# A change to a kernel

A Trainium2 kernel in raw Bass. Each change is traced through the code before it is run; then its result is given, and at the end why.

## The inputs

From the reference program:

~~~python
kernel_name = 'mk_metaformer_d1_conv_nhwc256_r4_3808c6'
~~~

The reference program's inputs, by name, type and shape:

~~~text
x: float32 [4, 32, 32, 64]
L0_conv_ln_g: float32 [64]
L0_conv_ln_b: float32 [64]
L0_conv_in_proj_w: float32 [256, 64]
L0_conv_conv_w: float32 [128, 4]
L0_conv_conv_b: float32 [128]
L0_conv_x_proj_w: float32 [36, 128]
L0_conv_dt_proj_w: float32 [128, 4]
L0_conv_dt_proj_b: float32 [128]
L0_conv_A_log: float32 [128, 16]
L0_conv_D: float32 [128]
L0_conv_out_proj_w: float32 [64, 128]
L0_conv_proj_w: float32 [64, 64]
L0_conv_proj_b: float32 [64]
L0_conv_skip_scale: float32 [1]
L0_ffn_gate_w: float32 [64, 8]
L0_ffn_gate_b: float32 [8]
L0_ffn_w1: float32 [8, 64, 256]
L0_ffn_b1: float32 [8, 256]
L0_ffn_w2: float32 [8, 256, 64]
L0_ffn_b2: float32 [8, 64]
~~~

## The kernel

This version passes the check below. Parts that the changes do not touch are left out, as marked.

~~~python
from contextlib import ExitStack
import concourse.bass as bass
from concourse import mybir
ALU = mybir.AluOpType
ACT = mybir.ActivationFunctionType
AX = mybir.AxisListType.X
F32 = mybir.dt.float32
BF16 = mybir.dt.bfloat16
I32 = mybir.dt.int32
P = 128
B, H, W, C = 4, 32, 32, 64
L = H * W
T = L // P
DI = 2 * C
N = 16
R = 4
TAPS = 4
HALF = 512
E, F = 8, 256
CAP = (B * L * 5 // 4 + E - 1) // E
ET = CAP // P
LN_C_EPS, LN_EPS = 1e-6, 1e-5
R_ONE, R_RES, R_PRB, R_ID, ROW = C, C + 1, 2 * C + 1, 2 * C + 2, 2 * C + 3
NOWHERE = 1 << 20
SENT = 16 * (T + 1)
class Chain:
    def __init__(self, eng, sem, turn, steps):
        self.eng, self.sem, self.base, self.steps, self.n = eng, sem, turn * steps, steps, 0
    def __call__(self, ins):
        self.n += 1
        assert self.n <= self.steps
        ins.then_inc(self.sem, 1)
        self.eng.wait_ge(self.sem, self.base + self.n)
    def end(self):
        assert self.n == self.steps, (self.n, self.steps)
def metaformer_layer(nc, x, ln_g, ln_b, in_proj_w, conv_w, conv_b, x_proj_w, dt_proj_w, dt_proj_b, A_log,
# ... lines 37 to 41 left out
    with ExitStack() as ctx:
        def sb(name, shape, dt=F32):
            return ctx.enter_context(nc.sbuf_tensor(name, shape, dt))
        def sem(name):
            return ctx.enter_context(nc.semaphore(name))
        Bp = ctx.enter_context(nc.psum_tensor("Bp", [P, L], F32))
        Cp = ctx.enter_context(nc.psum_tensor("Cp", [P, L], F32))
        Yp = ctx.enter_context(nc.psum_tensor("Yp", [P, L], F32))
        M0 = ctx.enter_context(nc.psum_tensor("M0", [P, HALF], F32))
        M1 = ctx.enter_context(nc.psum_tensor("M1", [P, HALF], F32))
        ident = sb("ident", [P, P])
        sel1 = sb("sel1", [96, 2 * N], BF16)
        sel = sb("sel", [96, 2 * N, P], BF16)
# ... lines 55 to 66 left out
        gcol = sb("gcol", [C, 1])
        bcol = sb("bcol", [C, 1])
        cw = sb("cw", [P, TAPS])
        cb = sb("cb", [P, 1])
        xbc = sb("xbc", [2 * N, P])
        xdt = sb("xdt", [R, P])
        dtw = sb("dtw", [P, R])
        dtb = sb("dtb", [P, 1])
        alog = sb("alog", [P, N])
        aneg = sb("aneg", [P, N])
        Dcol = sb("Dcol", [P, 1])
        wo = sb("wo", [C, P])
        pw = sb("pw", [C, C])
        pb = sb("pb", [1, C])
        last1 = sb("last1", [1, C + 1])
        gfold = sb("gfold", [C, C + 1])
        skcol = sb("skcol", [C, 1])
        skipI = sb("skipI", [C, C])
        gw = sb("gw", [C + 1, E])
        w1s = sb("w1s", [C, E, F])
        w2s = sb("w2s", [P, E, 2, C])
        b1r = sb("b1r", [2 * E, P])
        b1c = sb("b1c", [P, 2 * E])
        b2s = sb("b2s", [P, E, C])
        tapA = sb("tapA", [P, P])
        tapB = sb("tapB", [P, P])
        wzT = sb("wzT", [C, P])
        bcT = sb("bcT", [P, 2 * N])
        identb = sb("identb", [P, P], BF16)
        dtwT = sb("dtwT", [R, P])
        woT = sb("woT", [P, C])
        pwT = sb("pwT", [C, C])
        wdt = sb("wdt", [P, P])
        PW = sb("PW", [C + 1, C])
        xs_in = sb("xs_in", [P, B, T, C])
        u = sb("u", [P, B, L])
        sz = sb("sz", [P, B, L])
        delta = sb("delta", [P, L])
        du = sb("du", [P, B, L])
        parts = sb("parts", [96, B, L], BF16)
        fs = sb("fs", [P, 6, B * T])
        fz = sb("fz", [P, B, T, C])
        skx = fz
        zt = sb("zt", [P, T, C + 1])
        xnT = sb("xnT", [P, L + 3])
        rest = sb("rest", [P, T, 2 * N])
        bc = sb("bc", [P, T, 3, 2 * N], BF16)
        big = sb("big", [P, L], mybir.dt.uint8)
        tabs = sb("tabs", [P, L])
# ... lines 116 to 122 stand in the diff
        yt_free = yt
        bs = sb("bs", [P, 28, T])
# ... lines 125 to 128 left out
        rows = sb("rows", [P, T, ROW])
# ... lines 130 to 134 left out
        before = sb("before", [P, E, T + 1], BF16)
# ... lines 136 to 138 left out
        def within(buf, start, *dims):
            size = 1
            for d in dims:
                size *= d
            flat = buf[:, :, :].rearrange("p a l -> p (a l)")[:, start:start + size]
            names = "abcd"[:len(dims)]
            if len(dims) == 1:
                return flat
            return flat.rearrange(f"p ({' '.join(names)}) -> p {' '.join(names)}",
                                  **{k: d for k, d in zip(names[1:], dims[1:])})
        wi = within(dA, 0, 2, C)
# ... lines 150 to 171 stand in the diff
        (b_yt, b_yg, b_op, b_y2, b_sum, b_xm, b_sq, b_var, b_n2, b_tr, b_n2T, b_pr, b_t1, b_sum3, b_xm3, b_sq3,
         b_var3, b_h3, b_tr3, b_h3T, b_gate, b_ld, b_ex, b_oh, b_pos, b_idx, b_pool, b_dve, b_dve2, b_dve3, b_sent) = map(sem, (
             "b_yt b_yg b_op b_y2 b_sum b_xm b_sq b_var b_n2 b_tr b_n2T b_pr b_t1 b_sum3 b_xm3 b_sq3 "
             "b_var3 b_h3 b_tr3 b_h3T b_gate b_ld b_ex b_oh b_pos b_idx b_pool b_dve b_dve2 b_dve3 b_sent").split())
# ... lines 176 to 183 stand in the diff
            return buf[:, bass.ds(b, 1), q * HALF:(q + 1) * HALF].rearrange("p b l -> p (b l)")
        def at_tiles(buf, b):
            return buf[:, bass.ds(b, 1), :, :].rearrange("p b t c -> p (b t) c")
        def over(col, n):
            return col.unsqueeze(2).broadcast_to([P, col.shape[1], n])
        def first(b):
# ... lines 190 to 205 stand in the diff
                             (wo[:, :], out_proj_w), (pw[:, :], proj_w), (pb[:, :], proj_b.unsqueeze(0)),
                             (skcol[:, :], skip_scale.unsqueeze(0).broadcast_to([C, 1])),
                             (b1r[:, :], b1.rearrange("e (h f) -> (e h) f", h=2))):
                sp.dma_start(dst, src).then_inc(w_in, 16)
            sp.dma_start(xs_in[:, 1:B], x_dram[1:B].rearrange("b p t c -> p b t c")).then_inc(x_rest, 16)
# ... lines 211 to 223 left out
        def _(pool):
# ... lines 225 to 268 left out
            def input_norm(k, b0, b1):
                c, m = slice(b0 * T, b1 * T), (b1 - b0) * T
                z, xin = (buf[:, b0:b1].rearrange("p b t c -> p (b t) c") for buf in (fz, xs_in))
                pool.wait_ge(n_sum, k + 1)
                po.tensor_tensor(fs[:, 1, c], fs[:, 0, c], invC[:, 0:m], ALU.mult).then_inc(n_mean, 1)
                pool.wait_ge(n_mean, k + 1)
                po.tensor_tensor(z, xin, over(fs[:, 1, c], C), ALU.subtract).then_inc(n_xm, 1)
                pool.wait_ge(n_var, k + 1)
                link = Chain(pool, n_rstd, k, 3)
                link(po.tensor_tensor(fs[:, 3, c], fs[:, 2, c], in_scale[:, 0:m], ALU.mult))
                link(po.tensor_tensor(fs[:, 4, c], fs[:, 3, c], in_eps[:, 0:m], ALU.add))
                link(po.tensor_tensor(fs[:, 5, c], fs[:, 4, c], mhalf[:, 0:m], ALU.pow))
                link.end()
                po.tensor_tensor(z, z, over(fs[:, 5, c], C), ALU.mult).then_inc(n_z, 1)
            def scan(s, n):
                j = n // 2
                pool.wait_ge(s_ccp, 8 * s + j + 1)
# ... lines 286 to 292 stand in the diff
                    pool.wait_ge(f_ln, f + 1)
                    po.tensor_tensor(yt_free[:, :], te[:, :], yt_free[:, :], ALU.subtract).then_inc(f_lost, 1)
                    pool.wait_ge(f_lost, f + 1)
                    po.tensor_tensor(tabs[:, :], tabs[:, :], yt_free[:, :], ALU.add).then_inc(f_corr, 1)
            def back(g, n):
                if n in (3, 8):
# ... lines 299 to 302 left out
                    link(po.tensor_tensor(bs[:, o + 1, :], bs[:, o, :], invC[:, 0:T], ALU.mult))
                    src = (y2[:, :, :], rows[:, :, R_RES:R_RES + C])[k]
# ... lines 305 to 311 stand in the diff
                    link = links[k]
                    rstd(link, bs, o + 2, o + 3)
                    link.end()
# ... lines 315 to 328 stand in the diff
            links = [None, None]
            last_slot = po.to_reg(E * CAP - 1)
# ... lines 331 to 333 left out
            def step(s, has_front, has_back):
# ... lines 335 to 356 left out
            for i in range(3):
                pool.wait_ge(e_out[i], 16 * ET * len(range(i, E, 3)))
        @block.scalar
        def _(act):
            ac = nc.scalar
            def act_set():
                ac.preload_act_table_set("natural_log_exp_and_others")
# ... lines 364 to 394 stand in the diff
                    act.drain()
# ... lines 396 to 402 stand in the diff
                    ac.activation(yt_free[:, :], yt_free[:, :], ACT.Copy, bias=-1.0).then_inc(f_ln, 1)
                if n == 14:
                    act.wait_ge(f_btr, f + 1)
                    ac.activation(at(parts, f), M0b[0:96, :], ACT.Copy).then_inc(f_parts, 1)
            def decay(s, n):
                if not (first(s) and n < 3):
                    act.wait_ge(s_scan, 16 * s + n - 2)
                ac.activation(dA[:, n % 3, :], delta[:, :], ACT.Exp, scale=aneg[:, n:n + 1]).then_inc(s_dA, 1)
            def scan(s, n):
                if n + 2 < 16:
                    decay(s, n + 2)
                if n % 2:
                    j = n // 2
                    act.wait_ge(s_C, 16 * s + n + 1)
                    if not (first(s) and j < 2):
# ... lines 418 to 446 stand in the diff
                decay(s, 0)
                decay(s, 1)
# ... lines 449 to 455 left out
            with act.Fori(1, B - 1) as s:
                step(s, True, True)
# ... lines 458 to 537 stand in the diff
                    pe.wait_ge(f_lo, f + 1)
                    for t in range(T):
                        ins = te_.transpose(M0b[0:96, t * P:(t + 1) * P],
                                            bc[:, t, :, :].rearrange("p k r -> p (k r)"), identb[:, :])
                    ins.then_inc(f_btr, 1)
            def spread(dst, row, s, done):
                for q in range(2):
                    ins = te_.matmul(dst[:, HB[q]], sel[:, row, :], at_half(parts, s, q), start=True, stop=True)
                ins.then_inc(done, 1)
            def add_state(s, n):
                j = n // 2
                pe.wait_ge((s_pD, s_pP)[n % 2], 8 * s + j + 1)
                if n == 0 and not first(s):
                    pe.wait_ge(b_yt, s)
                for q in range(2):
                    ins = te_.matmul(Yp[:, HB[q]], idn, prod[:, 2 * (n % 2) + j % 2, HB[q]], start=(n == 0),
                                     stop=(n == 15), skip_group_check=True)
                ins.then_inc(s_sum, 1)
# ... lines 556 to 562 stand in the diff
                if n < 15:
                    pe.wait_ge((s_pD, s_ccp)[n % 2], 8 * s + j + 1)
                    spread(Cp, N + n + 1, s, s_C)
            def back(g, n):
                if n == 1:
                    pe.wait_ge(b_yg, g + 1)
                    for t in range(T):
# ... lines 570 to 577 stand in the diff
                    else:
                        pe.wait_ge((b_n2T, b_h3T)[k], 2 * g + 1)
                    src = (n2, rows)[k]
                    for t in range(4):
                        ins = te_.transpose(M1[0:C + 1, t * P:(t + 1) * P], src[:, 4 * q + t, 0:C + 1], idn)
                    ins.then_inc((b_tr, b_tr3)[k], 1)
                if n == 6:
                    pe.wait_ge(b_n2T, 2 * g + 2)
                    for t in range(T):
# ... lines 587 to 612 stand in the diff
                spread(Cp, N, s, s_C)
# ... lines 614 to 630 left out
            def turn(e):
                pe.wait_ge(e_in[e % 3], 16 * (e // 3 + 1))
                if e:
                    pe.wait_ge(e_xT, e)
# ... lines 635 to 677 stand in the diff
                dve.wait_ge(n_z, 1 if first(f) else 2)
                ve.tensor_copy(zt[:, :, 0:C], at_tiles(fz, f)).then_inc(f_z, 1)
            def front(f, n):
                if n in (2, 3):
                    q = n - 2
                    dve.wait_ge(f_top, 2 * f + q + 1)
                    ve.tensor_copy(xnT[C:P, 2 + q * HALF:2 + (q + 1) * HALF],
# ... lines 685 to 691 stand in the diff
                    ve.tensor_tensor(bc[:, :, 2, :], rest[:, :, :], bc[:, :, 1, :], ALU.subtract).then_inc(f_lo, 1)
                if n == 13:
                    dve.wait_ge(f_exp, f + 1)
                    ve.tensor_scalar(big[:, :], te[:, :], 2.0 ** -10, None, ALU.is_ge).then_inc(f_big, 1)
                if n == 15:
                    dve.wait_ge(f_corr, f + 1)
                    dve.wait_ge(f_big, f + 1)
                    ve.tensor_tensor(te[:, :], te[:, :], at(du, f), ALU.subtract)
                    dve.drain()
                    ve.copy_predicated(te[:, :], big[:, :], tabs[:, :]).then_inc(f_log, 1)
                    dve.wait_ge(f_log, f + 1)
                    if not first(f):
                        dve.wait_ge(s_dA, 16 * f)
                    ve.tensor_tensor(delta[:, :], te[:, :], trel[:, :], ALU.add).then_inc(f_delta, 1)
                    dve.wait_ge(f_delta, f + 1)
# ... lines 707 to 720 stand in the diff
                    if not (first(s) and j < 2):
                        dve.wait_ge(s_sum, 16 * s + n - 3)
                    ve.tensor_tensor(prod[:, j % 2, :], Cp[:, :], hb, ALU.mult).then_inc(s_pD, 1)
            def back(g, n):
                if n == 0:
                    dve.wait_ge(s_sum, 16 * g + 16)
                    ve.scalar_tensor_tensor(yt[:, :], at(u, g), Dcol[:, :], Yp[:, :], ALU.mult,
# ... lines 728 to 733 stand in the diff
                    dve.wait_ge(f_skx, g + 1)
# ... lines 735 to 742 stand in the diff
                    dve.wait_ge(b_pr, g + 1)
                    dve.wait_ge(b_sent, 16 + SENT * g)
                    t1 = rows[:, :, R_RES:R_RES + C]
# ... lines 746 to 752 stand in the diff
                    link(ve.tensor_reduce(bs[:, 20, :], lg, X, ALU.max))
                    ve.tensor_tensor(ld[:, :, :], lg, over(bs[:, 20, :], E), ALU.subtract).then_inc(b_ld, 1)
# ... lines 755 to 762 left out
                    ve.tensor_tensor_scan(before[:, :, :].rearrange("p e t -> p (e t)"),
                                          resets[:, :, :].rearrange("p e t -> p (e t)"),
                                          oh[:, :, :].rearrange("p e t -> p (e t)"), 0.0, ALU.mult,
                                          ALU.add).then_inc(b_oh, 1)
# ... lines 767 to 773 stand in the diff
                    link(ve.reciprocal(rows[:, :, R_PRB:R_PRB + 1], bs[:, 22, :].unsqueeze(2)))
                    ve.tensor_copy(rows[:, :, R_ID:R_ID + 1].bitcast(I32), ids[:, bass.ds(g, 1), :].rearrange(
# ... lines 776 to 781 left out
                    link(ve.tensor_scalar(bs[:, 25, :], bs[:, 24, :], float(CAP), float(2 * E * CAP), ALU.is_ge,
                                          ALU.mult))
# ... lines 784 to 807 stand in the diff
                if has_front:
# ... lines 809 to 822 left out
            for n in range(17):
# ... lines 824 to 839 stand in the diff
                link(ve.tensor_tensor(ok, y, y, ALU.is_equal))
                dve.wait_ge(e_diff, e + 1)
# ... lines 842 to 844 left out
                if e >= 2:
                    dve.wait_ge(e_out[(e - 2) % 3], 16 * ET * ((e - 2) // 3 + 1))
# ... lines 847 to 872 left out
~~~

## The check

Each version is built for the chip and then run in the instruction-level simulator with its race detector on. The run must end, and the outputs must be finite and agree with the reference within bounds. A version can fail by a data race, a semaphore race, a deadlock, NaN or inf, wrong values, a read of memory that it has not written, or a refusal by the build. The simulator fills memory that was never written with NaN and refuses most reads of bytes that still belong to an earlier tile.

## Change 1, to the kernel above

~~~diff
--- before.py
+++ after.py
@@ -116,7 +116,8 @@
         trel = sb("trel", [P, L])
         te = sb("te", [P, L])
         dA = sb("dA", [P, 3, L])
-        h = sb("h", [P, 4, L])
+        bx = sb("bx", [P, L])
+        h = sb("h", [P, 3, L])
         prod = sb("prod", [P, 4, L])
         csb = sb("csb", [P, 2, L])
         yt = sb("yt", [P, L])
@@ -150,22 +151,22 @@
         taps = within(dA, L, TAPS, C)
         squares = within(prod, 0, B * T, C)
         xe = within(h, 0, 3, ET, ROW)
-        xT = within(prod, 0, CAP)[0:C]
-        h0 = within(prod, L, CAP)
-        h1 = within(prod, 2 * L, CAP)
+        xT = within(prod, 0, 2, CAP)[0:C]
+        h0 = within(prod, 2 * CAP, 2, CAP)
+        h1 = within(prod, 4 * CAP, 2, CAP)
         ye = within(dA, 0, 4, ET, C)
-        yo = within(prod, 3 * L, 2, ET, C)
+        yo = within(dA, 4 * ET * C, 2, ET, C)
         fin = within(dA, 2 * L, ET, C).bitcast(I32)
         x_first, x_rest = sem("x_first"), sem("x_rest")
-        w_in, late_in = sem("w_in"), sem("late_in")
+        w_first, w_in, late_in = sem("w_first"), sem("w_in"), sem("late_in")
         pool_const, pool_init = sem("pool_const"), sem("pool_init")
         sel_done, taps_done = sem("sel_done"), sem("taps_done")
-        w_tr, w_ev, w_mm, w_ready, aneg_done, a_exp = (sem("w_tr"), sem("w_ev"), sem("w_mm"), sem("w_ready"),
-                                                       sem("aneg_done"), sem("a_exp"))
+        conv_tr, conv_ev, w_fold, w_tr, w_ev, w_mm, w_ready, aneg_done, a_exp = map(
+            sem, "conv_tr conv_ev w_fold w_tr w_ev w_mm w_ready aneg_done a_exp".split())
         n_sum, n_mean, n_xm, n_sq, n_var, n_rstd, n_z = map(sem, "n_sum n_mean n_xm n_sq n_var n_rstd n_z".split())
-        (f_z, f_tr, f_top, f_bot, f_mx, f_xcr, f_mz, f_zr, f_silu, f_sk, f_skx, f_bc, f_hi, f_rest, f_mid, f_lo, f_btr,
+        (f_z, f_tr, f_top, f_bot, f_mx, f_xcr, f_mz, f_zr, f_silu, f_gate, f_sk, f_skx, f_bc, f_hi, f_rest, f_mid, f_lo, f_btr,
          f_parts, f_dt, f_am, f_exp, f_ln, f_lost, f_corr, f_big, f_log, f_delta, f_du) = map(sem, (
-             "f_z f_tr f_top f_bot f_mx f_xcr f_mz f_zr f_silu f_sk f_skx f_bc f_hi f_rest f_mid f_lo f_btr "
+             "f_z f_tr f_top f_bot f_mx f_xcr f_mz f_zr f_silu f_gate f_sk f_skx f_bc f_hi f_rest f_mid f_lo f_btr "
              "f_parts f_dt f_am f_exp f_ln f_lost f_corr f_big f_log f_delta f_du").split())
         s_B, s_mul, s_dA, s_scan, s_C, s_ccp, s_pD, s_pP, s_sum = map(sem, (
             "s_B s_mul s_dA s_scan s_C s_ccp s_pD s_pP s_sum").split())
@@ -176,8 +177,8 @@
         fill_done = sem("fill_done")
         e_in = [sem(f"e_in{i}") for i in range(3)]
         e_out = [sem(f"e_out{i}") for i in range(3)]
-        e_tr, e_xT, e_up, e_h0, e_h1, e_dn, e_yo, e_dve, e_diff = map(sem, (
-            "e_tr e_xT e_up e_h0 e_h1 e_dn e_yo e_dve e_diff").split())
+        e_tr, e_xT, e_up, e_h0, e_h1, e_dn, e_y, e_yo, e_dve, e_diff = map(sem, (
+            "e_tr e_xT e_up e_h0 e_h1 e_dn e_y e_yo e_dve e_diff").split())
         def at(buf, b):
             return buf[:, bass.ds(b, 1), :].rearrange("p b l -> p (b l)")
         def at_half(buf, b, q):
@@ -190,16 +191,23 @@
             return isinstance(b, int) and b == 0
         def tiles(psum, n, k=T):
             return psum.rearrange("p (t c) -> p t c", t=k)[:, :, 0:n]
+        HB = [slice(0, HALF), slice(HALF, L)]
+        def bank(f, stage, q):
+            if not first(f):
+                return M0[:, :]
+            return {"norm": (M0[:, :], M1[:, :]), "conv": (Yp[:, HB[0]], Yp[:, HB[1]]),
+                    "gate": (Cp[:, HB[0]], Cp[:, HB[1]]), "skip": (M0[:, :],),
+                    "step": (Yp[:, HB[0]], Yp[:, HB[1]]), "rows": (M1[:, :],)}[stage][q]
+        def rows_psum(f):
+            return bank(f, "rows", 0)[:, 0:T * 2 * N].rearrange("p (t r) -> p t r", t=T)
         block = ctx.enter_context(nc.Block())
-        HB = [slice(0, HALF), slice(HALF, L)]
         M0b = M0[:, :].bitcast(BF16)
-        bc_psum = M0[:, 0:T * 2 * N].rearrange("p (t r) -> p t r", t=T)
         @block.sync
         def _(sp):
             sp.dma_start(xs_in[:, 0], x_dram[0]).then_inc(x_first, 16)
-            for dst, src in ((wi[:, :, :], in_proj_w.rearrange("(h p) c -> p h c", p=P)),
-                             (cw[:, :], conv_w),
-                             (gcol[:, :], ln_g.unsqueeze(1)), (bcol[:, :], ln_b.unsqueeze(1)),
+            for dst, src in ((wi[:, :, :], in_proj_w.rearrange("(h p) c -> p h c", p=P)), (cw[:, :], conv_w)):
+                sp.dma_start(dst, src).then_inc(w_first, 16)
+            for dst, src in ((gcol[:, :], ln_g.unsqueeze(1)), (bcol[:, :], ln_b.unsqueeze(1)),
                              (cb[:, :], conv_b.unsqueeze(1)), (dtb[:, :], dt_proj_b.unsqueeze(1)),
                              (xbc[:, :], x_proj_w[R:R + 2 * N, :]), (xdt[:, :], x_proj_w[0:R, :]),
                              (dtw[:, :], dt_proj_w), (alog[:, :], A_log), (Dcol[:, :], D.unsqueeze(1)),
@@ -286,7 +294,7 @@
                 pool.wait_ge(s_scan, 16 * s + n + 1)
                 if not (first(s) and j < 2):
                     pool.wait_ge(s_sum, 16 * s + n - 3)
-                po.tensor_tensor(prod[:, 2 + j % 2, :], h[:, 2 + j % 2, :], csb[:, j % 2, :],
+                po.tensor_tensor(prod[:, 2 + j % 2, :], h[:, 1 + j % 2, :], csb[:, j % 2, :],
                                  ALU.mult).then_inc(s_pP, 1)
             def front(f, n):
                 if n == 13:
@@ -305,7 +313,7 @@
                     po.tensor_tensor(bxm[:, :, :], src, over(bs[:, o + 1, :], C),
                                      ALU.subtract).then_inc((b_xm, b_xm3)[k], 1)
                     links[k] = link
-                if n in (4, 9):
+                if n in (4, 10):
                     k = 0 if n == 4 else 1
                     o = 10 * k
                     pool.wait_ge((b_var, b_var3)[k], g + 1)
@@ -315,14 +323,13 @@
                     dst = (n2[:, :, 0:C], rows[:, :, 0:C])[k]
                     po.tensor_tensor(dst, bxm[:, :, :], over(bs[:, o + 5, :], C),
                                      ALU.mult).then_inc((b_n2, b_h3)[k], 1)
-                if n == 15:
+                if n == 16:
                     pool.wait_ge(b_idx, g + 1)
                     po.tensor_tensor(slot[:, :], chosen[:, :], zero[:, :], ALU.add)
                     pool.drain()
                     po.dma_start(out_dram[bass.ds(g, 1)].rearrange("b p t c -> p (b t) c"),
                                  rows[:, :, R_RES:R_RES + C]).then_inc(b_sent, 16)
-                if n in (15, 16):
-                    for t in range(0, 2) if n == 15 else range(2, T):
+                    for t in range(T):
                         po.indirect_dma_start(slots_dram[:, :], bass.IndirectOffsetOnAxis(ap=slot[:, t:t + 1], axis=0),
                                               rows[:, t, :], None, bounds_check=last_slot,
                                               oob_is_err=False).then_inc(b_sent, 16)
@@ -364,31 +371,50 @@
             def front(f, n):
                 if n in (1, 2):
                     q = n - 1
+                    if first(f) and q == 0:
+                        act.wait_ge(w_in, 16 * 14)
                     act.wait_ge(f_tr, 2 * f + q + 1)
-                    ac.activation(xnT[0:C, 3 + q * HALF:3 + (q + 1) * HALF], M0[0:C, :], ACT.Identity,
+                    ac.activation(xnT[0:C, 3 + q * HALF:3 + (q + 1) * HALF], bank(f, "norm", q)[0:C], ACT.Identity,
                                   bias=bcol[:, :], scale=gcol[:, :]).then_inc(f_top, 1)
-                if n in (4, 5):
-                    q = n - 4
-                    act.wait_ge(f_mx, 2 * f + q + 1)
-                    ac.activation(at_half(u, f, q), M0[:, :], ACT.Identity, bias=cb[:, :]).then_inc(f_xcr, 1)
-                if n in (6, 7):
-                    q = n - 6
-                    act.wait_ge(f_mz, 2 * f + q + 1)
-                    ac.activation(at_half(sz, f, q), M0[:, :], ACT.Copy).then_inc(f_zr, 1)
-                if n == 7:
-                    act.drain()
-                    ac.activation(yt_free[:, :], at(u, f), ACT.Silu)
-                    ac.activation(at(u, f), at(u, f), ACT.Silu)
-                    ac.activation(at(sz, f), at(sz, f), ACT.Silu).then_inc(f_silu, 1)
-                    act_set()
+                if first(f):
+                    if n in (4, 5):
+                        q = n - 4
+                        act.wait_ge(f_mx, q + 1)
+                        ac.activation(u[:, 0, HB[q]], bank(f, "conv", q), ACT.Silu, bias=cb[:, :])
+                        ins = ac.activation(yt_free[:, HB[q]], bank(f, "conv", q), ACT.Silu, bias=cb[:, :])
+                        if q == 1:
+                            ins.then_inc(f_silu, 1)
+                    if n in (6, 7):
+                        q = n - 6
+                        act.wait_ge(f_mz, q + 1)
+                        ins = ac.activation(sz[:, 0, HB[q]], bank(f, "gate", q), ACT.Silu)
+                        if q == 1:
+                            ins.then_inc(f_gate, 1)
+                    if n == 7:
+                        act_set()
+                else:
+                    if n in (4, 5):
+                        q = n - 4
+                        act.wait_ge(f_mx, 2 * f + q + 1)
+                        ac.activation(at_half(u, f, q), M0[:, :], ACT.Identity, bias=cb[:, :]).then_inc(f_xcr, 1)
+                    if n in (6, 7):
+                        q = n - 6
+                        act.wait_ge(f_mz, 2 * f + q + 1)
+                        ac.activation(at_half(sz, f, q), M0[:, :], ACT.Copy).then_inc(f_zr, 1)
+                    if n == 7:
+                        act.drain()
+                        ac.activation(yt_free[:, :], at(u, f), ACT.Silu)
+                        ac.activation(at(u, f), at(u, f), ACT.Silu).then_inc(f_silu, 1)
+                        ac.activation(at(sz, f), at(sz, f), ACT.Silu).then_inc(f_gate, 1)
+                        act_set()
                 if n == 8:
                     act.wait_ge(f_sk, f + 1)
-                    ac.activation(at_tiles(skx, f), tiles(M0[:, :], C), ACT.Copy).then_inc(f_skx, 1)
+                    ac.activation(at_tiles(skx, f), tiles(bank(f, "skip", 0), C), ACT.Copy).then_inc(f_skx, 1)
                 if n in (10, 11):
                     q = n - 10
                     act.wait_ge(f_dt, 2 * f + q + 1)
-                    ac.activation(tabs[:, HB[q]], M0[:, :], ACT.Abs, bias=dtb[:, :])
-                    ac.activation(trel[:, HB[q]], M0[:, :], ACT.Relu, bias=dtb[:, :]).then_inc(f_am, 1)
+                    ac.activation(tabs[:, HB[q]], bank(f, "step", q), ACT.Abs, bias=dtb[:, :])
+                    ac.activation(trel[:, HB[q]], bank(f, "step", q), ACT.Relu, bias=dtb[:, :]).then_inc(f_am, 1)
                 if n == 11:
                     act.drain()
                     ac.activation(te[:, :], tabs[:, :], ACT.Exp, scale=-1.0).then_inc(f_exp, 1)
@@ -396,7 +422,7 @@
                     ac.activation(at(du, f), te[:, :], ACT.Square, scale=0.5 ** 0.5)
                 if n == 12:
                     act.wait_ge(f_bc, f + 1)
-                    ac.activation(bc[:, :, 0, :], bc_psum, ACT.Copy).then_inc(f_hi, 1)
+                    ac.activation(bc[:, :, 0, :], rows_psum(f), ACT.Copy).then_inc(f_hi, 1)
                     ac.activation(yt_free[:, :], te[:, :], ACT.Copy, bias=1.0)
                     act.drain()
                     ac.activation(tabs[:, :], yt_free[:, :], ACT.Ln)
@@ -418,29 +444,29 @@
                         act.wait_ge(s_pP, 8 * s + j - 1)
                     ac.activation(csb[:, j % 2, :], Cp[:, :], ACT.Copy).then_inc(s_ccp, 1)
             def back(g, n):
-                if n in (3, 8):
-                    k = n // 8
+                if n in (3, 9):
+                    k = n // 9
                     act.wait_ge((b_xm, b_xm3)[k], g + 1)
                     ac.activation((n2, rows)[k][:, :, 0:C], bxm[:, :, :], ACT.Square).then_inc((b_sq, b_sq3)[k], 1)
-                if n in (5, 6, 10, 11):
-                    k, q = n // 10, n % 5 if n < 10 else n - 10
+                if n in (5, 6, 11, 12):
+                    k, q = n // 11, (n - 5) % 6
                     act.wait_ge((b_tr, b_tr3)[k], 2 * g + q + 1)
                     ac.activation(bT[:, HB[q]], M1[0:C + 1, :], ACT.Copy).then_inc((b_n2T, b_h3T)[k], 1)
-                if n == 13:
+                if n == 14:
                     act.wait_ge(b_ld, g + 1)
                     ac.activation(lex[:, :, :], ld[:, :, :], ACT.Exp).then_inc(b_ex, 1)
-            act_set()
-            act.wait_ge(w_in, 16 * 16)
-            ac.activation(aneg[:, :], alog[:, :], ACT.Exp).then_inc(a_exp, 1)
+            ac.preload_act_table(ACT.Silu)
             def input_norm(k, b0, b1):
                 act.wait_ge(n_xm, k + 1)
                 ac.activation(squares[:, b0 * T:b1 * T, :], fz[:, b0:b1].rearrange("p b t c -> p (b t) c"),
                               ACT.Square).then_inc(n_sq, 1)
             input_norm(0, 0, 1)
-            for n in range(17):
+            for n in range(8):
                 front(0, n)
-                if n == 2:
-                    input_norm(1, 1, B)
+            ac.activation(aneg[:, :], alog[:, :], ACT.Exp).then_inc(a_exp, 1)
+            input_norm(1, 1, B)
+            for n in range(8, 16):
+                front(0, n)
             act.wait_ge(aneg_done, 1)
             def step(s, has_front, has_back):
                 act.wait_ge(f_delta, s + 1)
@@ -458,80 +484,101 @@
             step(B - 1, False, True)
             for n in range(17):
                 back(B - 1, n)
+            def channels(e):
+                act.wait_ge(e_tr, e + 1)
+                if e >= 2:
+                    act.wait_ge(e_up, 2 * (e - 1))
+                ac.activation(xT[:, e % 2, :], Bp[0:C, 0:CAP], ACT.Copy).then_inc(e_xT, 1)
+            channels(0)
             for e in range(E):
-                act.wait_ge(e_tr, e + 1)
-                if e:
-                    act.wait_ge(e_up, 2 * e)
-                ac.activation(xT[:, :], Bp[0:C, 0:CAP], ACT.Copy).then_inc(e_xT, 1)
                 act.wait_ge(e_up, 2 * e + 1)
-                if e:
-                    act.wait_ge(e_dn, e)
-                ac.activation(h0[:, :], Cp[:, 0:CAP], ACT.Relu, bias=b1c[:, 2 * e:2 * e + 1]).then_inc(e_h0, 1)
+                if e >= 2:
+                    act.wait_ge(e_dn, e - 1)
+                ac.activation(h0[:, e % 2, :], Cp[:, 0:CAP], ACT.Relu, bias=b1c[:, 2 * e:2 * e + 1]).then_inc(e_h0, 1)
+                act.wait_ge(e_up, 2 * e + 2)
+                ac.activation(h1[:, e % 2, :], Yp[:, 0:CAP], ACT.Relu,
+                              bias=b1c[:, 2 * e + 1:2 * e + 2]).then_inc(e_h1, 1)
+                if e + 1 < E:
+                    channels(e + 1)
         @block.tensor
         def _(pe):
             te_ = nc.tensor
             idn = ident[:, :]
-            pe.wait_ge(w_in, 16 * 16)
-            pe.wait_ge(pool_const, 4)
-            te_.transpose(Bp[0:C, 256:384], wi[:, 1, :], idn)
-            te_.transpose(Bp[:, 384:416], xbc[:, :], ident[0:2 * N, 0:2 * N])
-            te_.transpose(Bp[0:R, 512:640], dtw[:, :], idn)
-            te_.transpose(Bp[:, 640:704], wo[:, :], ident[0:C, 0:C])
-            te_.transpose(Bp[0:C, 704:768], pw[:, :], ident[0:C, 0:C])
-            te_.transpose(Bp[:, 768:784], b1r[:, :], ident[0:2 * E, 0:2 * E])
-            pe.wait_ge(taps_done, 1)
-            te_.transpose(Bp[:, 0:128], taps[:, 0:2, :].rearrange("p k c -> p (k c)"), idn)
-            te_.transpose(Bp[:, 128:256], taps[:, 2:4, :].rearrange("p k c -> p (k c)"), idn).then_inc(w_tr, 1)
-            pe.wait_ge(w_ev, 1)
-            te_.matmul(Cp[:, 0:P], xdt[:, :], dtwT[:, :], start=True, stop=True)
-            te_.matmul(Cp[0:C + 1, HALF:HALF + C], gfold[:, :], pwT[:, :], start=True, stop=False)
-            te_.matmul(Cp[0:C + 1, HALF:HALF + C], last1[:, :], pb[:, :], start=False, stop=True).then_inc(w_mm, 1)
-            pe.wait_ge(w_ready, 1)
+            def conv_weights():
+                pe.wait_ge(w_first, 16 * 2)
+                pe.wait_ge(pool_const, 4)
+                te_.transpose(Cp[0:C, 256:384], wi[:, 1, :], idn)
+                pe.wait_ge(taps_done, 1)
+                te_.transpose(Cp[:, 0:128], taps[:, 0:2, :].rearrange("p k c -> p (k c)"), idn)
+                te_.transpose(Cp[:, 128:256], taps[:, 2:4, :].rearrange("p k c -> p (k c)"), idn).then_inc(conv_tr, 1)
+            def other_weights():
+                te_.transpose(Bp[:, 384:416], xbc[:, :], ident[0:2 * N, 0:2 * N])
+                te_.transpose(Bp[0:R, 512:640], dtw[:, :], idn)
+                te_.transpose(Bp[:, 640:704], wo[:, :], ident[0:C, 0:C])
+                te_.transpose(Bp[0:C, 704:768], pw[:, :], ident[0:C, 0:C])
+                te_.transpose(Bp[:, 768:784], b1r[:, :], ident[0:2 * E, 0:2 * E]).then_inc(w_tr, 1)
+            def weight_products():
+                pe.wait_ge(w_ev, 1)
+                te_.matmul(Bp[:, 0:P], xdt[:, :], dtwT[:, :], start=True, stop=True)
+                te_.matmul(Bp[0:C + 1, 784:784 + C], gfold[:, :], pwT[:, :], start=True, stop=False)
+                te_.matmul(Bp[0:C + 1, 784:784 + C], last1[:, :], pb[:, :], start=False, stop=True).then_inc(w_mm, 1)
+                pe.wait_ge(w_ready, 1)
             def front(f, n):
                 if n in (0, 1):
                     q = n
                     if q == 0:
                         pe.wait_ge(f_z, f + 1)
-                        if not first(f):
+                    if not first(f):
+                        if q == 0:
                             pe.wait_ge(f_parts, f)
-                    else:
-                        pe.wait_ge(f_top, 2 * f + 1)
+                        else:
+                            pe.wait_ge(f_top, 2 * f + 1)
                     for t in range(4):
-                        ins = te_.transpose(M0[0:C + 1, t * P:(t + 1) * P], zt[:, 4 * q + t, :], idn)
+                        ins = te_.transpose(bank(f, "norm", q)[0:C + 1, t * P:(t + 1) * P], zt[:, 4 * q + t, :], idn)
                     ins.then_inc(f_tr, 1)
                 if n in (3, 4):
                     q = n - 3
                     pe.wait_ge(f_bot, 2 * f + q + 1)
                     if q == 0:
                         pe.wait_ge(f_top, 2 * f + 2)
-                    if q == 1:
-                        pe.wait_ge(f_xcr, 2 * f + 1)
-                    te_.matmul(M0[:, :], tapA[:, :], xnT[:, q * HALF:(q + 1) * HALF], start=True, stop=False)
-                    te_.matmul(M0[:, :], tapB[:, :], xnT[:, 2 + q * HALF:2 + (q + 1) * HALF], start=False,
+                    if q == 1 and not first(f):
+                        pe.wait_ge(f_xcr, 2 * f - 1)
+                    if first(f):
+                        pe.wait_ge(conv_ev, 1)
+                    dst = bank(f, "conv", q)
+                    te_.matmul(dst, tapA[:, :], xnT[:, q * HALF:(q + 1) * HALF], start=True, stop=False)
+                    te_.matmul(dst, tapB[:, :], xnT[:, 2 + q * HALF:2 + (q + 1) * HALF], start=False,
                                stop=True).then_inc(f_mx, 1)
                 if n in (5, 6):
                     q = n - 5
-                    pe.wait_ge((f_xcr, f_zr)[q], 2 * f + 2 - q)
-                    te_.matmul(M0[:, :], wzT[:, :], xnT[0:C, 3 + q * HALF:3 + (q + 1) * HALF], start=True,
+                    if not first(f):
+                        pe.wait_ge((f_xcr, f_zr)[q], 2 * f - q)
+                    te_.matmul(bank(f, "gate", q), wzT[:, :], xnT[0:C, 3 + q * HALF:3 + (q + 1) * HALF], start=True,
                                stop=True).then_inc(f_mz, 1)
                 if n == 7:
-                    pe.wait_ge(f_zr, 2 * f + 2)
+                    if first(f):
+                        pe.wait_ge(w_fold, 1)
+                    else:
+                        pe.wait_ge(f_zr, 2 * f)
                     for t in range(T):
-                        ins = te_.matmul(M0[:, t * C:(t + 1) * C], xnT[0:C, 3 + t * P:3 + (t + 1) * P], skipI[:, :],
+                        ins = te_.matmul(bank(f, "skip", 0)[:, t * C:(t + 1) * C], xnT[0:C, 3 + t * P:3 + (t + 1) * P], skipI[:, :],
                                          start=True, stop=True)
                     ins.then_inc(f_sk, 1)
                 if n in (9, 10):
                     q = n - 9
                     if q == 0:
                         pe.wait_ge(f_silu, f + 1)
-                        pe.wait_ge(f_skx, f + 1)
-                    else:
-                        pe.wait_ge(f_am, 2 * f + 1)
-                    te_.matmul(M0[:, :], wdt[:, :], at_half(u, f, q), start=True, stop=True).then_inc(f_dt, 1)
+                    if not first(f):
+                        if q == 0:
+                            pe.wait_ge(f_skx, f + 1)
+                        else:
+                            pe.wait_ge(f_am, 2 * f + 1)
+                    te_.matmul(bank(f, "step", q), wdt[:, :], at_half(u, f, q), start=True, stop=True).then_inc(f_dt, 1)
                 if n == 11:
-                    pe.wait_ge(f_am, 2 * f + 2)
+                    if not first(f):
+                        pe.wait_ge(f_am, 2 * f + 2)
                     for t in range(T):
-                        ins = te_.matmul(M0[:, t * 2 * N:(t + 1) * 2 * N], yt_free[:, t * P:(t + 1) * P], bcT[:, :],
+                        ins = te_.matmul(bank(f, "rows", 0)[:, t * 2 * N:(t + 1) * 2 * N], yt_free[:, t * P:(t + 1) * P], bcT[:, :],
                                          start=True, stop=True)
                     ins.then_inc(f_bc, 1)
                 if n == 13:
@@ -556,7 +603,7 @@
             def scan(s, n):
                 j = n // 2
                 if n < 15:
-                    pe.wait_ge(s_scan, 16 * s + n + 1)
+                    pe.wait_ge(s_mul, 16 * s + n + 1)
                     spread(Bp, n + 1, s, s_B)
                 if n:
                     add_state(s, n - 1)
@@ -570,8 +617,8 @@
                         ins = te_.matmul(M1[:, t * C:(t + 1) * C], yt[:, t * P:(t + 1) * P], woT[:, :], start=True,
                                          stop=True)
                     ins.then_inc(b_op, 1)
-                if n in (4, 5, 9, 10):
-                    k, q = n // 9, (n - 4) % 5
+                if n in (4, 5, 10, 11):
+                    k, q = n // 10, (n - 4) % 6
                     if q == 0:
                         pe.wait_ge((b_n2, b_h3)[k], g + 1)
                         pe.wait_ge((b_y2, b_t1)[k], g + 1)
@@ -587,26 +634,33 @@
                         ins = te_.matmul(M1[:, t * C:(t + 1) * C], bT[:, t * P:(t + 1) * P], PW[:, :], start=True,
                                          stop=True)
                     ins.then_inc(b_pr, 1)
-                if n == 11:
+                if n == 12:
                     pe.wait_ge(late_in, 16 * 5)
                     pe.wait_ge(b_h3T, 2 * g + 2)
                     for t in range(T):
                         ins = te_.matmul(M1[:, t * E:(t + 1) * E], bT[:, t * P:(t + 1) * P], gw[:, :], start=True,
                                          stop=True)
                     ins.then_inc(b_gate, 1)
-                if n == 13:
+                if n == 14:
                     pe.wait_ge(b_oh, g + 1)
                     te_.matmul(M1[:, T * E:2 * T * E], tri[:, :], oh[:, :, 1:T + 1], start=True, stop=False,
                                skip_group_check=True)
                     te_.matmul(M1[:, T * E:2 * T * E], ones[:, :], before[:, :, 0:T], start=False, stop=True,
                                skip_group_check=True).then_inc(b_pos, 1)
-            for n in range(17):
+            conv_weights()
+            for n in range(7):
+                front(0, n)
+            pe.wait_ge(w_fold, 1)
+            other_weights()
+            front(0, 7)
+            weight_products()
+            for n in range(9, 14):
                 front(0, n)
             pe.wait_ge(sel_done, 1)
             def step(s, has_front, has_back):
                 pe.wait_ge(f_parts, s + 1)
                 if has_back:
-                    pe.wait_ge(s_scan, 16 * s)
+                    pe.wait_ge(s_mul, 16 * s)
                 spread(Bp, 0, s, s_B)
                 if has_back:
                     pe.wait_ge(s_ccp, 8 * s)
@@ -635,43 +689,43 @@
                 for k in range(ET):
                     ins = te_.transpose(Bp[0:C, k * P:(k + 1) * P], xe[:, e % 3, k, 0:C], idn)
                 ins.then_inc(e_tr, 1)
-            cols = [slice(0, HALF), slice(HALF, CAP)]
-            turn(0)
-            for e in range(E):
+            def up(e):
                 pe.wait_ge(e_xT, e + 1)
                 for k, dst in enumerate((Cp, Yp)):
                     if e:
                         pe.wait_ge((e_h0, e_h1)[k], e)
-                    for c in cols:
-                        ins = te_.matmul(dst[:, c], w1s[:, e, k * P:(k + 1) * P], xT[:, c], start=True, stop=True)
+                    for c in (slice(0, HALF), slice(HALF, CAP)):
+                        ins = te_.matmul(dst[:, c], w1s[:, e, k * P:(k + 1) * P], xT[:, e % 2, c], start=True,
+                                         stop=True)
                     ins.then_inc(e_up, 1)
-                if e + 1 < E:
-                    turn(e + 1)
+            def down(e):
                 pe.wait_ge(e_h0, e + 1)
                 pe.wait_ge(e_h1, e + 1)
                 if e >= 2:
-                    pe.wait_ge(e_yo, e - 1)
+                    pe.wait_ge(e_y, e - 1)
                 for k in range(ET):
                     for i, hid in enumerate((h0, h1)):
-                        ins = te_.matmul((M0, M1)[e % 2][:, k * C:(k + 1) * C], hid[:, k * P:(k + 1) * P],
+                        ins = te_.matmul((M0, M1)[e % 2][:, k * C:(k + 1) * C], hid[:, e % 2, k * P:(k + 1) * P],
                                          w2s[:, e, i, :], start=(i == 0), stop=(i == 1))
                 ins.then_inc(e_dn, 1)
+            turn(0)
+            up(0)
+            turn(1)
+            for e in range(E):
+                if e + 1 < E:
+                    up(e + 1)
+                if e + 2 < E:
+                    turn(e + 2)
+                down(e)
         @block.vector
         def _(dve):
             ve = nc.vector
             X = mybir.AxisListType.X
-            dve.wait_ge(w_in, 16 * 16)
-            for k in range(TAPS):
-                ins = ve.tensor_scalar(taps[:, k, :], wi[:, 0, :], cw[:, k:k + 1], None, ALU.mult)
-            ins.then_inc(taps_done, 1)
-            dve.wait_ge(pool_const, 4)
-            ve.tensor_scalar(gfold[:, 0:C], ident[0:C, 0:C], gcol[:, :], None, ALU.mult)
-            ve.tensor_copy(gfold[:, C:C + 1], bcol[:, :])
-            ve.tensor_scalar(skipI[:, :], ident[0:C, 0:C], skcol[:, :], None, ALU.mult)
-            def input_norm(k, b0, b1):
-                c = slice(b0 * T, b1 * T)
+            def input_sum(k, c):
                 dve.wait_ge((x_first, x_rest)[k], 16)
-                ve.reduce_sum(fs[:, 0, c], xs_in[:, b0:b1].rearrange("p b t c -> p (b t) c"), X).then_inc(n_sum, 1)
+                ve.reduce_sum(fs[:, 0, c], xs_in[:, :, :, :].rearrange("p b t c -> p (b t) c")[:, c, :],
+                              X).then_inc(n_sum, 1)
+            def input_squares(k, c):
                 dve.wait_ge(n_sq, k + 1)
                 ve.reduce_sum(fs[:, 2, c], squares[:, c, :], X).then_inc(n_var, 1)
             def normed_tiles(f):
@@ -685,7 +739,7 @@
                                    xnT[0:C, 3 + q * HALF:3 + (q + 1) * HALF]).then_inc(f_bot, 1)
                 if n == 12:
                     dve.wait_ge(f_hi, f + 1)
-                    ve.tensor_tensor(rest[:, :, :], bc_psum, bc[:, :, 0, :], ALU.subtract).then_inc(f_rest, 1)
+                    ve.tensor_tensor(rest[:, :, :], rows_psum(f), bc[:, :, 0, :], ALU.subtract).then_inc(f_rest, 1)
                     dve.wait_ge(f_rest, f + 1)
                     ve.tensor_copy(bc[:, :, 1, :], rest[:, :, :]).then_inc(f_mid, 1)
                     dve.wait_ge(f_mid, f + 1)
@@ -707,14 +761,18 @@
                     ve.tensor_tensor(at(du, f), delta[:, :], at(u, f), ALU.mult).then_inc(f_du, 1)
             def scan(s, n):
                 j, own = n // 2, n % 2 == 0
+                if not (first(s) and n == 0):
+                    dve.wait_ge(s_scan, 16 * s + n)
                 dve.wait_ge(s_B, 16 * s + n + 1)
-                ve.tensor_tensor(Bp[:, :], Bp[:, :], at(du, s), ALU.mult).then_inc(s_mul, 1)
+                ve.tensor_tensor(bx[:, :], Bp[:, :], at(du, s), ALU.mult).then_inc(s_mul, 1)
                 dve.wait_ge(s_mul, 16 * s + n + 1)
                 dve.wait_ge(s_dA, 16 * s + n + 1)
-                hb = h[:, 2 * (n % 2) + j % 2, :]
+                hb = h[:, 0 if own else 1 + j % 2, :]
+                if own and not (first(s) and j == 0):
+                    dve.wait_ge(s_pD, 8 * s + j)
                 if not own and not (first(s) and j < 2):
                     dve.wait_ge(s_pP, 8 * s + j - 1)
-                ve.tensor_tensor_scan(hb, dA[:, n % 3, :], Bp[:, :], 0.0, ALU.mult, ALU.add).then_inc(s_scan, 1)
+                ve.tensor_tensor_scan(hb, dA[:, n % 3, :], bx[:, :], 0.0, ALU.mult, ALU.add).then_inc(s_scan, 1)
                 if own:
                     dve.wait_ge(s_scan, 16 * s + n + 1)
                     dve.wait_ge(s_C, 16 * s + n + 1)
@@ -728,6 +786,7 @@
                                             ALU.add).then_inc(b_yt, 1)
                 if n == 1:
                     dve.wait_ge(b_yt, g + 1)
+                    dve.wait_ge(f_gate, g + 1)
                     ve.tensor_tensor(yt[:, :], yt[:, :], at(sz, g), ALU.mult).then_inc(b_yg, 1)
                 if n == 2:
                     dve.wait_ge(b_op, g + 1)
@@ -735,8 +794,8 @@
                     ve.tensor_tensor(y2[:, :, :], tiles(M1[:, :], C), at_tiles(skx, g), ALU.add).then_inc(b_y2, 1)
                     dve.wait_ge(b_y2, g + 1)
                     ve.reduce_sum(bs[:, 0, :], y2[:, :, :], X).then_inc(b_sum, 1)
-                if n in (3, 8):
-                    k = n // 8
+                if n in (3, 9):
+                    k = n // 9
                     dve.wait_ge((b_sq, b_sq3)[k], g + 1)
                     ve.reduce_sum(bs[:, 10 * k + 2, :], (n2, rows)[k][:, :, 0:C], X).then_inc((b_var, b_var3)[k], 1)
                 if n == 7:
@@ -746,7 +805,7 @@
                     ve.tensor_tensor(t1, tiles(M1[:, :], C), at_tiles(xs_in, g), ALU.add).then_inc(b_t1, 1)
                     dve.wait_ge(b_t1, g + 1)
                     ve.reduce_sum(bs[:, 10, :], t1, X).then_inc(b_sum3, 1)
-                if n == 12:
+                if n == 13:
                     link = Chain(dve, b_dve, g, 3)
                     lg = tiles(M1[:, 0:T * E], E)
                     dve.wait_ge(b_gate, g + 1)
@@ -767,7 +826,7 @@
                     dve.wait_ge(b_oh, g + 1)
                     link(ve.tensor_copy(oh[:, :, 0:1], before[:, :, T:T + 1]))
                     link.end()
-                if n == 14:
+                if n == 15:
                     dve.wait_ge(b_ex, g + 1)
                     link = Chain(dve, b_dve3, g, 7)
                     link(ve.reduce_sum(bs[:, 22, :], lex[:, :, :], X))
@@ -784,24 +843,39 @@
                     link(ve.tensor_tensor(bs[:, 26, :], bs[:, 24, :], bs[:, 23, :], ALU.add))
                     link.end()
                     ve.tensor_tensor(chosen[:, :], bs[:, 26, :], bs[:, 25, :], ALU.add).then_inc(b_idx, 1)
-            input_norm(0, 0, 1)
+            one, rest_of_x = slice(0, T), slice(T, B * T)
+            input_sum(0, one)
+            dve.wait_ge(w_first, 16 * 2)
+            for k in range(TAPS):
+                ins = ve.tensor_scalar(taps[:, k, :], wi[:, 0, :], cw[:, k:k + 1], None, ALU.mult)
+            ins.then_inc(taps_done, 1)
+            input_squares(0, one)
+            dve.wait_ge(conv_tr, 1)
+            for dst, src in ((tapA[:, :], Cp[:, 0:128]), (tapB[:, :], Cp[:, 128:256]), (wzT[:, :], Cp[0:C, 256:384])):
+                ins = ve.tensor_copy(dst, src)
+            ins.then_inc(conv_ev, 1)
+            normed_tiles(0)
+            front(0, 2)
+            front(0, 3)
+            dve.wait_ge(w_in, 16 * 14)
+            dve.wait_ge(pool_const, 4)
+            ve.tensor_scalar(gfold[:, 0:C], ident[0:C, 0:C], gcol[:, :], None, ALU.mult)
+            ve.tensor_copy(gfold[:, C:C + 1], bcol[:, :])
             ve.tensor_copy(identb[:, :], ident[:, :])
+            ve.tensor_scalar(skipI[:, :], ident[0:C, 0:C], skcol[:, :], None, ALU.mult).then_inc(w_fold, 1)
             dve.wait_ge(w_tr, 1)
-            for dst, src in ((tapA[:, :], Bp[:, 0:128]), (tapB[:, :], Bp[:, 128:256]), (wzT[:, :], Bp[0:C, 256:384]),
-                             (bcT[:, :], Bp[:, 384:416]), (dtwT[:, :], Bp[0:R, 512:640]), (woT[:, :], Bp[:, 640:704]),
+            for dst, src in ((bcT[:, :], Bp[:, 384:416]), (dtwT[:, :], Bp[0:R, 512:640]), (woT[:, :], Bp[:, 640:704]),
                              (pwT[:, :], Bp[0:C, 704:768]), (b1c[:, :], Bp[:, 768:784])):
                 ins = ve.tensor_copy(dst, src)
             ins.then_inc(w_ev, 1)
             dve.wait_ge(w_mm, 1)
-            ve.tensor_copy(wdt[:, :], Cp[:, 0:P])
-            ve.tensor_copy(PW[:, :], Cp[0:C + 1, HALF:HALF + C]).then_inc(w_ready, 1)
+            ve.tensor_copy(wdt[:, :], Bp[:, 0:P])
+            ve.tensor_copy(PW[:, :], Bp[0:C + 1, 784:784 + C]).then_inc(w_ready, 1)
+            input_sum(1, rest_of_x)
+            ve.tensor_copy(sel[:, :, :], sel1[:, :].unsqueeze(2).broadcast_to([96, 2 * N, P])).then_inc(sel_done, 1)
             dve.wait_ge(a_exp, 1)
             ve.tensor_scalar(aneg[:, :], aneg[:, :], -1.0, None, ALU.mult).then_inc(aneg_done, 1)
-            normed_tiles(0)
-            for n in range(4):
-                front(0, n)
-            input_norm(1, 1, B)
-            ve.tensor_copy(sel[:, :, :], sel1[:, :].unsqueeze(2).broadcast_to([96, 2 * N, P])).then_inc(sel_done, 1)
+            input_squares(1, rest_of_x)
             for n in range(4, 16):
                 front(0, n)
             def step(s, has_front, has_back):
@@ -824,16 +898,12 @@
                 back(B - 1, n)
             dve.wait_ge(late_in, 16 * 5)
             for e in range(E):
-                dve.wait_ge(e_up, 2 * e + 2)
-                if e:
-                    dve.wait_ge(e_dn, e)
-                ve.tensor_scalar(h1[:, :], Yp[:, 0:CAP], b1c[:, 2 * e + 1:2 * e + 2], 0.0, ALU.add,
-                                 ALU.max).then_inc(e_h1, 1)
-                link = Chain(dve, e_dve, e, 6)
+                link = Chain(dve, e_dve, e, 5)
                 y, cl, ok, diff = (ye[:, i] for i in range(4))
                 dve.wait_ge(e_dn, e + 1)
-                link(ve.tensor_tensor(y, tiles((M0, M1)[e % 2][:, 0:ET * C], C, ET),
-                                      b2s[:, e, :].unsqueeze(1).broadcast_to([P, ET, C]), ALU.add))
+                ve.tensor_tensor(y, tiles((M0, M1)[e % 2][:, 0:ET * C], C, ET),
+                                 b2s[:, e, :].unsqueeze(1).broadcast_to([P, ET, C]), ALU.add).then_inc(e_y, 1)
+                dve.wait_ge(e_y, e + 1)
                 link(ve.tensor_tensor(y, y, xe[:, e % 3, :, R_PRB:R_PRB + 1].broadcast_to([P, ET, C]), ALU.mult))
                 ve.tensor_tensor(diff, y, y, ALU.subtract).then_inc(e_diff, 1)
                 ve.tensor_scalar(cl, y, 1e4, -1e4, ALU.min, ALU.max)
~~~

### Trace

1. Hunks in order.
 - `h` shrinks to 3 slots and `bx` is added.
 - `xT`, `h0`, `h1` become double slots in `prod`. `yo` moves to `dA`.
 - New semaphores: `w_first`, `conv_tr`, `conv_ev`, `w_fold`, `f_gate`, `e_y`.
 - `bank`/`rows_psum` spread batch 0's front over M0, M1, Yp and Cp.
 - SP splits the weights 2 + 14.
 - Pool reads `h[:, 1 + j % 2]`; back stages move one slot later; all sends go to n = 16.
 - ACT's front is split by `first(f)`, and ACT's expert loop takes over h1.
 - PE's weights are split in three, `Bp` is released on `s_mul`, and the expert loop is re-pipelined.
 - DVE's prologue is reordered, its scan goes through `bx`, and its expert chain has 5 links.

2. Space and views.
 - h falls from 4 to 3 slots and bx takes one, so the sum is unchanged.
 - CAP = 640, ET = 5, ROW = 131. `xe` needs 3·5·131 = 1965 of 3072.
 - In `prod` (4096), xT is 0–1280, h0 1280–2560, h1 2560–3840.
 - In `dA` (3072), ye is 0–1280, yo 1280–1920, fin 2048–2368. Nothing overlaps.

3. Does any `w_in` wait miss? The old list had 16 DMAs: wi, cw, then fourteen others.
 - ACT and DVE now wait `16 * 14`, and the conv path waits `w_first` 32. Both are full totals, so no partial DMA count is trusted.
 - PE's `other_weights` reads xbc, dtw, wo, pw, b1r behind `w_fold`, which DVE raises after its `w_in` wait.
 - Any `w_in` wait in Pool's omitted lines cannot be checked.

4. Startup cycle?
 - DVE: sum 0, taps, squares 0, `conv_tr`, `conv_ev`, `normed_tiles(0)`, fronts 2 and 3, `w_fold`, `w_tr`, `w_ev`, `w_mm`, `w_ready`, sum 1, sel, `a_exp`, squares 1.
 - PE: conv weights, fronts 0–6, `w_fold`, other weights, front 7, products, fronts 9–13.
 - ACT: square 0, fronts up to 7, aneg, square 1, fronts 8–15.
 - PE's fronts 0–6 need only `f_z`, `f_top`, `f_bot`, `conv_ev`, all raised before DVE's `w_fold`. ACT's fronts 4–7 need only `f_mx` and `f_mz`.
 - `n_xm` 2 needs `n_sum` 2, which DVE raises before waiting on `a_exp` or `n_sq` 2. No cycle appears.

5. Batch-0 PSUM banks.
 - M0 and M1 hold the norm halves; conv is in Yp's two banks. Is Cp free for gate? The weight transposes in Cp are copied out before `conv_ev`, and PE waits for that at n = 3.
 - Skip rewrites M0 after `pe.wait_ge(f_top, 2 * f + 2)`. Step rewrites Yp after `f_silu`, raised on ACT's last conv read; ScalarE's queue is strict FIFO. Rows rewrites M1 after the same f_top 2.

6. The dropped `f_skx` wait: can `M0b` be overwritten at n = 13 while ACT reads skip? PE waits `f_lo`, which follows `f_rest`, which follows `f_hi`. ACT issues f_hi after skx and after `act.drain()` at n = 11, so the read is finished.
 - The same drain precedes `f_parts`, which PE awaits before step 0 writes Cp (gate) and Yp (step). Gate and step reads are therefore closed too.

7. Products in Bp: columns 0–127 lie in bank 0, 784–847 in bank 1. `w_ev` comes after DVE's last read of both banks. The PW pair uses start then accumulate, with no other group open there. `w_ready` precedes `spread(Bp, 0, …)`.

8. Shifted counts for f ≥ 1. Batch 0 raises no `f_xcr` or `f_zr`. At f = 1, n = 4 waits f_xcr 1, n = 5 waits 2, n = 6 waits f_zr 1, n = 7 waits 2. Each equals what ACT has raised. At f = 3 they are 5, 6, 5, 6, also matching.
 - `f_silu` now fires after u and the yt_free copy. sz is covered by `f_gate`, which DVE awaits at back n = 1 with g + 1.

9. Scan. At s = 0, n = 0: bx is written, scanned into h[0], and pD reads it. At n = 1, `s_scan` ≥ 1 guards bx, and the result goes to h[1]. At n = 2, `s_pD` ≥ 1 guards h[0]. At n = 3 h[2], at n = 5 h[1] after `s_pP` ≥ 1. At s = 3, n = 15 bx waits 63.
 - Bp may be refilled on `s_mul`, since only the multiply reads it now; step s waits 16·s. Pool's index 1 + j % 2 matches.

10. Back indices. DVE/ACT n = 3, 9 give k = 0, 1. ACT 5, 6, 11, 12 give k 0,0,1,1 and q 0,1,0,1. PE 4, 5, 10, 11 give the same.
 - Order: Pool 8 xm3, ACT/DVE 9, Pool 10 h3, PE 10–11 with ACT 11–12, gate 12, DVE 13, ACT/PE 14, DVE 15, Pool 16. Every producer sits in the same or an earlier slot.
 - Sends are still 1 + T, so SENT = 144 holds. `slot` is rewritten only after DVE's b_sent wait leads to b_idx.
 - The interleave inside `step` is partly omitted.

11. Experts.
 - PE runs turn 0, up 0, turn 1, then up 1, turn 2, down 0. ACT's channels(1) follows its e = 0 relus, which need only e_up 2.
 - At e = 2, channels waits e_up 2 (up 0 finished), and h0 waits e_dn 1; h1 follows in the same queue.
 - up(2) waits e_h0 2 and e_h1 2. down(2) waits e_y 1, DVE's read of M0. At e = 7, down waits e_y 6.
 - turn(3) waits e_in[0] ≥ 32 after down(0) has been issued. The loader's waits are left out; three slots suit this depth.
 - The DVE chain loses one link, from 6 to 5, and `e_y` replaces its wait.

12. Prologue ordering of `sel1`: DVE's sel copy now precedes the `n_sq` 2 wait. It still follows `pool_const` 4 and `n_z` 1. The writer of sel1 is left out, so this stays open.
 - `ac.preload_act_table(ACT.Silu)` is a builder name not shown elsewhere. As to tables, Exp comes after `act_set()` at n = 7, and the Trainium skill's ScalarE page says copy and identity appear in every set as filler.

13. Weighing. No printed line gives a fault. The riskiest new access is the M0b transpose over skip without an f_skx wait, closed by `pe.wait_ge(f_lo, f + 1)` through f_hi and the drain. What remains is unseen: sel1's writer, the expert loader, aliases in omitted lines. The forecast is a pass.

Verdict before the run: it passes the check (chance of passing: 77 in 100).

### Result

The version passed the check.

## Why change 1 passed

A near version failed with a data race:

~~~text
RaceCondition: Single-core race (core 0)
WRITE(bx) without proper synchronization with prior op READ(bx) which is DVE instruction #41, but this WRITE is only synchronized with DVE instructions through #40.
Prior Instruction I-2241 : DVE TensorScalarPtr wait:S[s_dA]>=2 out=[dt.float32@h_set+1024:[[3072, 128], [1, 1024]]] in=[dt.float32@dA_set+1024:[[3072, 128], [1, 1024]], 0, dt.float32@bx_set:[[1024, 128], [1, 1024]]] op0=AluOpType.mult reverse0=False op1=AluOpType.add reverse1=False apply_transpose=False is_tensor_scalar_addr=False is_scalar_tensor_tensor=True is_tensor_tensor_scan=True negate_second_output=False  update:S[s_scan]++1
[cut]
~~~

From that version to this one:

~~~diff
--- before.py
+++ after.py
@@ -762,4 +762,6 @@
             def scan(s, n):
                 j, own = n // 2, n % 2 == 0
+                if not (first(s) and n == 0):
+                    dve.wait_ge(s_scan, 16 * s + n)
                 dve.wait_ge(s_B, 16 * s + n + 1)
                 ve.tensor_tensor(bx[:, :], Bp[:, :], at(du, s), ALU.mult).then_inc(s_mul, 1)
@@ -767,4 +769,6 @@
                 dve.wait_ge(s_dA, 16 * s + n + 1)
                 hb = h[:, 0 if own else 1 + j % 2, :]
+                if own and not (first(s) and j == 0):
+                    dve.wait_ge(s_pD, 8 * s + j)
                 if not own and not (first(s) and j < 2):
                     dve.wait_ge(s_pP, 8 * s + j - 1)
~~~

The change most easily breaks at the single buffer `bx`. In the passing kernel the multiply wrote `Bp` in place, and PE refilled `Bp` only after `pe.wait_ge(s_scan, 16 * s + n + 1)`, so `s_B` also told DVE that the previous scan had finished. PE now waits on `s_mul`, so `s_B` proves only that the previous multiply is done.

The near version shows the gap. I-2241 waits `s_dA` >= 2 and writes `h_set+1024`, slot 1, so it is the scan of s = 0, n = 1, numbered #41. The refused WRITE is then likely the multiply of n = 2: its `s_B` >= 3 comes from a spread that waited `s_mul` >= 2, which covers DVE only through #40. The multiply of n = 1 escaped, since an even n already waits on its own `s_scan` before the product.

`dve.wait_ge(s_scan, 16 * s + n)` supplies the missing order: `s_scan` >= 2 at n = 2, 63 at s = 3, n = 15. The deciding rule is the message's: a write must be synchronized with the earlier read even when both are DVE instructions. The vector page measures stale same-engine read-after-write without a semaphore. This write-after-read pair on a chip is not run.

The trace in hindsight. The forecast was right. Step 9 decided it: it followed `bx` under the `s_scan` wait and saw that `Bp` is released on `s_mul`. Its printed `bx` waits were at n = 1 and at s = 3, n = 15, where the preceding even step's own wait already protects the buffer; n = 2 is the first trip that needs the new line. Step 13 ranked the `M0b` transpose as riskiest, not `bx`. Its counts (63, 144, 32, e_y 6) recompute. 

Left-out lines carried part of steps 3, 10, 11 and 12: Pool's possible `w_in` waits, the interleave, the expert loader and the writer of `sel1`. The pass settles these for the simulator, together with `preload_act_table`; it settles nothing about the chip.

To carry over. When a producer's release is moved from the second consumer's semaphore to the first's, check which buffer relied on the old one for its reuse, and try the trip that follows an odd scan, on which no other wait stands, as well as the trip that follows an even one.
